# A change to a kernel

A Trainium2 kernel in raw Bass for eight cores. Each change is traced through the code before it is run; then its result is given, and at the end why.

## The inputs

From the reference program:

~~~python
kernel_name = 'mk_prb_d1_jaxref_r8_a3f553'
~~~

The reference program's inputs, by name, type and shape, before any split over the cores:

~~~text
L0_attn_hidden_states: float32 [2, 2048, 128]
L0_attn_Wqkv: float32 [128, 384]
L0_attn_bqkv: float32 [384]
L0_attn_Wout: float32 [128, 128]
L0_attn_bout: float32 [128]
L0_ffn_Wqkv: float32 [6, 128, 3072]
L0_ffn_q_scale: float32 [6, 64]
L0_ffn_k_scale: float32 [6, 64]
L0_ffn_Wo: float32 [6, 1024, 128]
L0_ffn_ln_g: float32 [6, 128]
L0_ffn_ln_b: float32 [6, 128]
L0_ffn_W1: float32 [6, 128, 682]
L0_ffn_b1: float32 [6, 682]
L0_ffn_W2: float32 [6, 341, 128]
L0_ffn_b2: float32 [6, 128]
~~~

## The kernel

This version passes the check below. Parts that the changes do not touch are left out, as marked.

~~~python
import math
from collections import namedtuple
from contextlib import ExitStack
import numpy as np
import concourse.bass as bass
from concourse import mybir
P = 128
BATCH, SEQ, D = 2, 2048, 128
DEPTH, HEADS, DH = 6, 16, 64
INNER = HEADS * DH
WIN = 32
WINS = P // WIN
HALF = DH // 2
QK_SCALE = 8.0
FF = int(D * 4 * 2 / 3)
FK = 3
FROWS = [P, P, FF - 2 * P]
NH, NDH, NM = 16, 8, 64
NL = SEQ // NM
PINV_ITERS = 6
PAIRS = NH // 2
EPS = 1e-5
CORES = 8
PER_BATCH = CORES // BATCH
REACH = 2 + WIN
SLAB_TILES = 5
SLAB = SLAB_TILES * P
HALO_TILES = 1
LOCAL = HALO_TILES + SLAB_TILES
OWN = -(-(SEQ - SLAB) // (PER_BATCH - 1))
assert OWN + REACH * (DEPTH - 1) <= SLAB
ENDS = [min(SLAB + i * OWN, SEQ) for i in range(PER_BATCH)]
# ... lines 33 to 36 left out
UH = HEADS // 2
# ... lines 38 to 44 left out
C_IDENT = C_ROT + 4 * LOCAL * DH
# ... lines 46 to 53 left out
TILES = [(layer, t) for layer in range(DEPTH) for t in range(0 if layer == 0 else HALO_TILES, LOCAL)]
FIRST = [TILES.index((layer, 0 if layer == 0 else HALO_TILES)) for layer in range(DEPTH)]
N_TILES = len(TILES)
N_UNITS = 2 * N_TILES
LAST_LAG = 8
# ... lines 59 to 62 left out
def constants(core):
    first = core % PER_BATCH == 0
    start = ENDS[core % PER_BATCH] - SLAB - HALO_TILES * P
    half = np.arange(0, DH, 2, dtype=np.float32)
# ... lines 67 to 92 left out
def after(eng, sem, n):
    if n >= 0:
        eng.wait_ge(sem, n + 1)
def run_steps(step, n_units, lag, unit, lead=0):
    for s in range(-lead, n_units + lag):
        step(lambda k: unit(s - k) if 0 <= s - k < n_units else None)
def attention_unit(g):
    n = g // 2
    return Unit(g, g % 2, n, n % 2, *TILES[n])
def plain_unit(g):
    return Unit(g, 0, g, g % 2, 0, g)
def final_unit(layer):
    return 2 * (FIRST[layer + 1] if layer + 1 < DEPTH else N_TILES) - 1 if layer >= 0 else -1
def program(nc, hid, slab, a_wqkv, a_bqkv, a_wout, a_bout, wqkv, q_scale, k_scale, wo, ln_g, ln_b, w1, b1, w2, b2,
# ... lines 107 to 109 left out
    ALU, ACT, AX = mybir.AluOpType, mybir.ActivationFunctionType, mybir.AxisListType
    ctx = ExitStack()
    with ctx:
        def sb(name, shape, dt=fp32, scope=ctx):
            return scope.enter_context(nc.sbuf_tensor(name, shape, dt))
        def sem(name):
            return ctx.enter_context(nc.semaphore(name))
        psum = ctx.enter_context(nc.psum_tensor("psum", [P, 8 * 512], fp32))
        bank = [psum[:, i * 512:(i + 1) * 512] for i in range(8)]
        xa = sb("xa", [P, LOCAL * P + 1])
        att = sb("att", [P, SLAB_TILES, D])
        consts = sb("consts", [P, C_MASK])
        rot = consts[:, C_ROT:C_IDENT].rearrange("p (k t d) -> p k t d", k=4, t=LOCAL)
        ident = consts[:, C_IDENT:C_IDENT + P]
# ... lines 124 to 130 left out
        x_in, c_in, m_in, p_in, s_init = sem("x_in"), sem("c_in"), sem("m_in"), sem("p_in"), sem("s_init")
        s_stat, s_ln, s_norm, s_tr, s_put, f_par = (sem(n) for n in ("s_stat", "s_ln", "s_norm", "s_tr", "s_put", "f_par"))
        def rows(h):
            return slice(64 * h, 64 * h + 64)
# ... lines 135 to 142 stand in the diff
        w_high, w_low, f_tab = (sem(n) for n in ("w_high", "w_low", "f_tab"))
        def load_wqkv(sp, layer, i):
            k = (PIECES * layer + i) % STAGES
# ... lines 146 to 157 stand in the diff
                last = nc.gpsimd.tensor_tensor(
                    tab[:, layer % 2, k, :, dst], rot[:, k, :, src * HALF:(src + 1) * HALF],
                    scales[:, k // 2, layer:layer + 1, dst].broadcast_to([P, LOCAL, HALF]), ALU.mult)
# ... lines 161 to 167 stand in the diff
            xq = sb("xq", [P, SLAB], scope=ny)
            xl = sb("xl", [P, NM], scope=ny)
            a_land, a_in = sem("a_land"), sem("a_in")
            aw = sb("aw", [P, 3 * D], scope=ny)
# ... lines 172 to 186 left out
            with ExitStack() as scope:
# ... lines 188 to 192 left out
                GROUPS = [(4 * i, 4) for i in range(CHUNKS)] + [(BT, 4), (BT + 4, LOCAL - 4)]
                BATCHES = [(0, 8), (8, LN_TILES)]
                STATS = 7
                x_first, x_zero, s_newton = sem("x_first"), sem("x_zero"), sem("s_newton")
                with nc.Block() as block:
                    @block.sync
                    def _(sp):
# ... lines 200 to 232 left out
                    def _(pool):
                        nc.gpsimd.memset(xa[64:P, 0:1], 0.0).then_inc(x_zero, 1)
                        pool.wait_ge(x_zero, 1)
                        nc.gpsimd.memset(par[:, :, :], 0.0).then_inc(f_par, 1)
                        for n in range(CHUNKS):
                            after(pool, a_kT, n)
                            c = slice(n * CHUNK, (n + 1) * CHUNK)
                            nc.gpsimd.tensor_tensor(kT_lo[:, c], kT[:, n % 2, :], kT_hi[:, c], ALU.subtract).then_inc(a_klo, 1)
                        pool.wait_ge(a_in, 64)
                        pool.wait_ge(s_init, 3)
                        nc.gpsimd.tensor_tensor(att[:, :, :], att[:, :, :], about[:, :].unsqueeze(1).broadcast_to([P, SLAB_TILES, D]),
                                                ALU.add).then_inc(a_bias, 1)
                    @block.vector
                    def _(dve):
                        mean, var, diff, r, sq = (small[:, k, :] for k in (0, 1, 2, 4, 5))
                        def moments(n):
                            first, end = BATCHES[n]
# ... lines 250 to 263 left out
                        def normalise(n):
                            first, end = BATCHES[n]
# ... lines 266 to 312 left out
                    def _(act):
# ... lines 314 to 320 left out
                        def put(n):
                            first, count = GROUPS[n]
# ... lines 323 to 334 left out
                        def step(at):
                            u = at(0)
                            if u:
                                after(act, a_k_mm, u.g)
                                after(act, a_klo, u.g - 2)
                                nc.scalar.activation(kT[:, u.slot, :], bank[2 + u.slot][:, :], ACT.Identity, bias=ab[:, 1:2])
                                nc.scalar.activation(kT_hi[:, u.n * CHUNK:(u.n + 1) * CHUNK], bank[2 + u.slot][:, :], ACT.Identity,
                                                     bias=ab[:, 1:2]).then_inc(a_kT, 1)
                                after(act, a_v_mm, u.g)
                                after(act, a_vtr, u.g - 2)
                                nc.scalar.activation(vTc[:, u.slot, :], bank[4 + u.slot][:, :], ACT.Identity,
                                                     bias=ab[:, 2:3]).then_inc(a_vT, 1)
                            u = at(1)
                            if u:
                                after(act, a_vtr, u.g)
                                nc.scalar.copy(vt[:, u.n * 4:u.n * 4 + 4, :], bank[6 + u.slot][:, :].rearrange("p (a c) -> p a c", a=4))\
                                    .then_inc(a_v, 1)
# ... lines 352 to 360 left out
                    def _(pe):
                        pe.wait_ge(c_in, 16)
                        def step(at):
                            u = at(0)
                            if u:
                                x = xb[:, u.n * CHUNK:(u.n + 1) * CHUNK]
                                after(pe, s_put, u.n)
                                after(pe, a_kT, u.g - 2)
                                nc.tensor.matmul(bank[2 + u.slot][:, :], aw[:, D:2 * D], x, start=True, stop=True).then_inc(a_k_mm, 1)
                                after(pe, a_vT, u.g - 2)
                                nc.tensor.matmul(bank[4 + u.slot][:, :], aw[:, 2 * D:3 * D], x, start=True, stop=True).then_inc(a_v_mm, 1)
                            u = at(1)
                            if u:
                                after(pe, a_vT, u.g)
                                after(pe, a_v, u.g - 2)
                                for j in range(4):
                                    last = nc.tensor.transpose(bank[6 + u.slot][:, j * P:(j + 1) * P], vTc[:, u.slot, j * P:(j + 1) * P], ident)
                                last.then_inc(a_vtr, 1)
# ... lines 379 to 403 left out
            with ExitStack() as inner:
# ... lines 405 to 411 left out
                pick = sb("pick", [P, 2, 2 * NDH], scope=inner)
                b_s, b_half, b_max, b_e, b_sum, b_rs, b_z, b_tr, b_u, b_zT, b_ztr, b_pick = (
                    sem(n) for n in ("b_s", "b_half", "b_max", "b_e", "b_sum", "b_rs", "b_z", "b_tr", "b_u", "b_zT", "b_ztr", "b_pick"))
                b_pT_act, b_pT_dve = sem("b_pT_act"), sem("b_pT_dve")
                with nc.Block() as block:
                    @block.gpsimd
                    def _(pool):
                        for k, v in enumerate((7.0, 15.0, 13.0)):
                            for h in range(2):
                                last = nc.gpsimd.tensor_scalar(idc[rows(h), k, :], ident[rows(h), rows(h)], v, None, ALU.mult)
                        last.then_inc(c_x, 1)
                    @block.vector
                    def _(dve):
# ... lines 425 to 430 stand in the diff
                            dve.wait_ge(c_x, 1)
                            dve.wait_ge(c_s, 1)
                            nc.vector.tensor_reduce(m2[:, :], s2, AX.X, ALU.max).then_inc(c_x, 1)
# ... lines 434 to 436 left out
                        def landmarks_norm():
                            dve.wait_ge(c_x, 4)
                            nc.vector.tensor_reduce(d2[:, :], e2[:, :, :], AX.X, ALU.add).then_inc(c_x, 1)
# ... lines 440 to 444 left out
                        def step(at):
# ... lines 446 to 486 left out
                    def _(act):
                        def step(at):
# ... lines 489 to 508 left out
                    def _(pe):
# ... lines 510 to 540 left out
                        def step(at):
# ... lines 542 to 574 left out
                        run_steps(step, PAIRS, 2, plain_unit)
            with ExitStack() as inner:
                x2T, viT, kvT, ti = (sb(n, [P, GR, PER, NM], scope=inner) for n in ("x2T", "viT", "kvT", "ti"))
# ... lines 578 to 584 stand in the diff
                    def product(out_bank, left_T, right, g):
                        for j in range(PER):
                            for h in range(2):
                                last = nc.tensor.matmul(out_bank[rows(h), j * NM:(j + 1) * NM], left_T[rows(h), g, j, :],
# ... lines 589 to 591 left out
                    def _(pe):
# ... lines 593 to 598 left out
                        for it in range(PINV_ITERS):
# ... lines 600 to 612 left out
                            for g in range(GR):
                                after(pe, i_t3, n + g)
                                product(bank[2 * g + 1], ti, v, g).then_inc(i_vn, 1)
# ... lines 616 to 620 left out
                        last.then_inc(y_mm_a, 1)
                    @block.sync
                    def _(sp):
                        for i in range(STAGES, PIECES):
# ... lines 625 to 631 stand in the diff
                            nc.gpsimd.tensor_copy(wqkv_hi[:, 0, c], stage[:, i % STAGES, :]).then_inc(w_high, 1)
                            pool.wait_ge(w_high, i + 1)
                            nc.gpsimd.tensor_tensor(wqkv_lo[:, 0, c], stage[:, i % STAGES, :], wqkv_hi[:, 0, c], ALU.subtract).then_inc(w_low, 1)
# ... lines 635 to 640 stand in the diff
                            n = GR * it
                            for k, (ready, done) in enumerate(((i_kv, i_t1), (i_a, i_t2), (i_b, i_t3))):
                                for g in range(GR):
                                    after(dve, ready, n + g)
                                    if k == 0:
                                        after(dve, i_vn, n + g - GR)
# ... lines 647 to 654 stand in the diff
                            after(act, c_xT, g)
                            nc.scalar.copy(x2T[:, g, :, :], lane(2 * g)).then_inc(i_v, 1)
                        for it in range(PINV_ITERS):
                            n = GR * it
                            for g in range(GR):
                                after(act, i_kvt, n + g)
                                nc.scalar.copy(kvT[:, g, :, :], lane(2 * g + 1)).then_inc(i_kvT, 1)
                            for g in range(GR):
                                after(act, i_vn, n + g)
                                nc.scalar.mul(viT[:, g, :, :], lane(2 * g + 1), 0.25).then_inc(i_v, 1)
        with ExitStack() as scope:
            def buf(name, shape, dt=fp32):
                return sb(name, shape, dt, scope)
# ... lines 668 to 672 left out
            rc, rs = (buf(n, [P, 2, 2, UH, 2, HALF]) for n in ("rc", "rs"))
# ... lines 674 to 682 left out
            oT = buf("oT", [P, 2, 2, 4, P])
            stats, mv, ve = buf("stats", [P, 2, 6]), buf("mv", [P, 2, 2]), buf("ve", [P, 2, 1])
            lv, v0, v1, vr = (buf(n, [P, 2, 1]) for n in ("lv", "v0", "v1", "vr"))
            xn = buf("xn", [P, P])
            xnT = buf("xnT", [P, P])
# ... lines 688 to 700 stand in the diff
            q_sq, k_sq, v_raw = sem("q_sq"), sem("k_sq"), sem("v_raw")
            ss_sum, ss_ready, ln_done, r0_ready = (sem(n) for n in ("ss_sum", "ss_ready", "ln_done", "r0_ready"))
            nt_sq, nt_half, r_ready = sem("nt_sq"), sem("nt_half"), sem("r_ready")
            q_used, k_used, rot_q, rot_k = sem("q_used"), sem("k_used"), sem("rot_q"), sem("rot_k")
            qn_ready, kn_ready, qT_mm, kT_mm = sem("qn_ready"), sem("kn_ready"), sem("qT_mm"), sem("kT_mm")
            qb_ready, halo_ready, kb_ready = sem("qb_ready"), sem("halo_ready"), sem("kb_ready")
            s_mm, max_done, sub_done, e_ready = (sem(n) for n in ("s_mm", "max_done", "sub_done", "e_ready"))
            den_done, rden_ready, p_ready = sem("den_done"), sem("rden_ready"), sem("p_ready")
            pT_mm, pT_ready, av_mm, oT_ready = (sem(n) for n in ("pT_mm", "pT_ready", "av_mm", "oT_ready"))
            y_mm, y_used = sem("y_mm"), sem("y_used")
            v2_ready = [sem("v2_ready0"), sem("v2_ready1")]
            v2_tail = sem("v2_tail")
            f1_mm, f1_stat, f1_mv, f1_ve, f1_ln, f1_r0, f1_nt, f1_r = (
                sem(n) for n in ("f1_mm", "f1_stat", "f1_mv", "f1_ve", "f1_ln", "f1_r0", "f1_nt", "f1_r"))
            f2_norm, f2_tr, f2_xT = (sem(n) for n in ("f2_norm", "f2_tr", "f2_xT"))
            f2_gate, f2_val, f2_gelu, f2_h, f2_y, f2_halo, f2_res = (
                sem(n) for n in ("f2_gate", "f2_val", "f2_gelu", "f2_h", "f2_y", "f2_halo", "f2_res"))
            bA, bT, bS, bX, bO, bY, bF = bank[0:2], bank[2], bank[3], bank[4], bank[5], bank[6], bank[7]
            s1 = psum[:, 0:NH * NM].rearrange("p (h m) -> p h m", m=NM)
            def before(n):
# ... lines 721 to 726 stand in the diff
                return u if u and u.half == 0 else None
# ... lines 728 to 741 stand in the diff
                                s = u.g - 2 * FIRST[layer - 1]
                                for i in range(PIECES):
                                    if max(0, 2 * FIRST[layer - 1] + i - 2) == u.g:
                                        load_wqkv(sp, layer, i)
                                if s == 9:
# ... lines 747 to 757 stand in the diff
                            after(sp, v_raw, u.g)
# ... lines 759 to 762 left out
                            for x in range(2):
                                tok, by_win = vtok[:, u.slot, x, :, :, :], v2[x * 64:x * 64 + 2 * WIN, u.slot, :, :, :, :]
                                sp.dma_start(by_win[WIN:2 * WIN, 0, :, :, :], tok[0:WIN, :, :, :]).then_inc(v2_ready[u.slot], 16)
# ... lines 766 to 772 stand in the diff
                    nc.gpsimd.memset(kb[:, :, :, P:P + WIN], 0.0).then_inc(init, 1)
                    def q_normal(u):
# ... lines 775 to 777 left out
                        nc.gpsimd.tensor_tensor(qkn[:, 0, :, :], rc[:, u.half, 0, :, :, :].rearrange("p h f d -> p h (f d)"),
                                                r[:, u.half, 0:UH].unsqueeze(2).broadcast_to([P, UH, DH]), ALU.mult).then_inc(qn_ready, 1)
# ... lines 780 to 813 left out
                    def p_normal(u):
                        after(pool, rden_ready, u.g)
                        nc.gpsimd.tensor_tensor(e[:, u.half, :, :], e[:, u.half, :, :],
                                                rden[:, u.half, :].unsqueeze(2).broadcast_to([P, UH, 2 * WIN]),
                                                ALU.mult).then_inc(p_ready, 1)
                    def own_normal(t):
# ... lines 820 to 826 stand in the diff
                        run(low_and_tables, at(0))
# ... lines 828 to 835 stand in the diff
                        after(act, f2_gate, u.n)
                        after(act, f2_h, u.n - 1)
                        for k in range(FK):
# ... lines 839 to 913 left out
                    def v_copy(u):
# ... lines 915 to 917 left out
                            act.wait_ge(v2_ready[u.slot], V2_TILE * (u.n // 2))
# ... lines 919 to 936 stand in the diff
                        run(q_square, at(0))
                        run(exponent, at(2))
                        run(k_square, at(0))
                        run(x_high, first_half(at(-1)))
                        run(q_copy, at(1))
                        run(xn_copy, tile(at(7)))
                        run(p_copy, at(3))
                        run(k_copy, at(1))
                        run(ffn_root, tile(at(6)))
# ... lines 946 to 955 stand in the diff
                    def add_to_stream(source, t, done, scalar, op0):
                        for h in range(2):
                            dst = xa[rows(h), t * P + h:(t + 1) * P + h]
# ... lines 959 to 962 left out
                    nc.vector.tensor_tensor(par_halo[:, :], par[:, 0, B_B2:B_B2 + 1], earlier, ALU.mult).then_inc(f2_halo, 1)
# ... lines 964 to 1009 left out
                    def ffn_add(v):
# ... lines 1011 to 1013 left out
                        if v.n < HALO_TILES:
                            add_to_stream(y2, v.t, f2_halo, earlier, ALU.mult)
                            dve.wait_ge(f2_halo, 2)
                            for h in range(2):
                                dst = xa[rows(h), v.t * P + h:(v.t + 1) * P + h]
# ... lines 1019 to 1034 left out
                    def attention_add(u):
# ... lines 1036 to 1038 left out
                        else:
                            for h in range(2):
                                dst = xa[rows(h), u.t * P + h:(u.t + 1) * P + h]
# ... lines 1042 to 1053 left out
                    def newton(u, f):
# ... lines 1055 to 1067 left out
                        if f:
                            after(dve, f1_nt, 2 * f.n)
                            nc.vector.scalar_tensor_tensor(out=v1[:, i, :], in0=v1[:, i, :], scalar=-0.5, in1=ve[:, i, :], op0=ALU.mult,
                                                           op1=ALU.mult).then_inc(f1_nt, 1)
                        if u:
# ... lines 1073 to 1075 left out
                            nc.vector.scalar_tensor_tensor(out=r[:, h, :], in0=r1[:, :], scalar=1.5, in1=r0[:, h, :],
                                                           op0=ALU.add, op1=ALU.mult).then_inc(r_ready, 1)
                        if f:
# ... lines 1079 to 1091 stand in the diff
                            .then_inc(d_sub, 1)
                    def own_denominators(t):
# ... lines 1094 to 1103 stand in the diff
                        run(ffn_aggregate, tile(at(6)))
                        run(subtract, at(2))
                        run(ffn_normal, tile(at(7)))
                        run(ffn_variance, tile(at(6)))
                        run(ffn_add, tile(at(8)))
                        run(q_rotate, at(0))
                        run(squares, at(0))
                        run(denominators, at(2))
                        run(attention_add, tile(at(5)))
                        run(reciprocals, at(2))
# ... lines 1114 to 1123 stand in the diff
                        c, lb = slice(first + u.half * UW, first + (u.half + 1) * UW), u.layer % 2
# ... lines 1125 to 1134 left out
                    def k_turn(u):
                        after(pe, kn_ready, u.g)
                        after(pe, qb_ready, u.g)
                        for c in range(UP):
                            last = nc.tensor.transpose(bT[:, c * P:(c + 1) * P], qkn[:, 1, 2 * c:2 * c + 2, :].rearrange("p a d -> p (a d)"), ident)
                        last.then_inc(kT_mm, 1)
                    def v_project(u):
                        after(pe, q_used, u.g)
                        project(u, bA[0][:, :], 2 * INNER, v_mm)
                    def gate(u):
                        pe.wait_ge(w1_in, 16 * (u.layer + 1))
                        after(pe, f2_xT, u.n)
                        after(pe, pT_ready, min(u.g + 4, N_UNITS - 1))
                        up(u, bX, FF, f2_gate)
                    def scores(u):
# ... lines 1150 to 1153 left out
                        for c in range(UP):
                            for w in range(WINS):
                                i = ((c // 2 * 2 + w // 2) * 2 + c % 2) * 2 * WIN
                                for a in range(2):
                                    at_row = (w % 2 * 2 + a) * WIN
                                    last = nc.tensor.matmul(
                                        bS[at_row:at_row + WIN, i:i + 2 * WIN], qb[rows(a), c, w * WIN:(w + 1) * WIN],
                                        kb[rows(a), u.half, c, w * WIN:w * WIN + 2 * WIN], start=False, stop=True, skip_group_check=True)
                        last.then_inc(s_mm, 1)
                    def value(u):
                        pe.wait_ge(w1_in, 16 * (u.layer + 1))
                        after(pe, f2_xT, u.n)
                        after(pe, oT_ready, min(u.g + 3, N_UNITS - 1))
                        up(u, bO, 0, f2_val)
                    def x_turn(u):
                        after(pe, y_used, u.n)
                        after(pe, f2_xT, u.n - 1)
                        nc.tensor.transpose(bF[:, 0:P], xa[:, u.t * P:(u.t + 1) * P], ident).then_inc(f1_mm, 1)
# ... lines 1172 to 1177 left out
                    def q_project(u):
                        if u.half == 0:
                            pe.wait_ge(w_low, pieces_done(u.layer))
                            after(pe, xs_low, u.n)
                        after(pe, v_raw, u.g - 1)
                        project(u, bA[0][:, :], 0, q_mm)
                    def ffn_out(u):
                        pe.wait_ge(w2_in, 32 * (u.layer + 1))
                        after(pe, f2_h, u.n)
# ... lines 1187 to 1196 stand in the diff
                            after(pe, f2_gelu, (u.g - 5) // 2)
                        for i in range(4):
                            last = nc.tensor.transpose(bX[:, i * P:(i + 1) * P], e[:, u.half, 2 * i:2 * i + 2, :].rearrange("p a d -> p (a d)"), ident)
                        last.then_inc(pT_mm, 1)
                    def xn_turn(u):
                        after(pe, f2_norm, u.n)
                        nc.tensor.transpose(bF[:, P:2 * P], xn[:, :], ident).then_inc(f2_tr, 1)
                    def q_turn(u):
                        after(pe, qn_ready, u.g)
                        after(pe, kb_ready, u.g - 1)
                        for c in range(UP):
# ... lines 1208 to 1213 stand in the diff
                        pe.wait_ge(v2_tail, V2_TAIL * (u.n + 1))
# ... lines 1215 to 1218 left out
                        for a in range(2):
                            for w in range(WINS):
                                for h in range(2):
                                    last = nc.tensor.matmul(
                                        by_pair[rows(h), a, :, w, :], v2[:, u.slot, w, u.half, a * 2 + h, :],
                                        pT[:, u.half, a * 2 + w // 2, w % 2 * 2 + h, :, :], start=True, stop=True)
                        last.then_inc(av_mm, 1)
                    def project_out(u):
                        pe.wait_ge(wo_in, 16 * (u.layer + 1))
                        after(pe, oT_ready, u.g)
                        if u.half == 0:
# ... lines 1230 to 1239 stand in the diff
                        after(pe, d_sub, t - 1)
                        for c in range(2):
# ... lines 1242 to 1267 stand in the diff
                        run(scores, at(2))
                        run(value, tile(at(8)))
                        run(x_turn, tile(at(6)))
                        run(k_project, at(0))
                        run(q_project, at(0))
                        run(ffn_out, tile(at(8)))
                        run(p_turn, at(3))
                        run(xn_turn, tile(at(7)))
# ... lines 1276 to 1307 stand in the diff
    import concourse.bacc as bacc
# ... lines 1309 to 1315 left out
shared["L0_ffn_Wo"].reshape(DEPTH, HEADS // 2, P, D).transpose(0, 2, 1, 3))
    in_maps = []
    for core in range(CORES):
        batch, end = x[core // PER_BATCH], ENDS[core % PER_BATCH]
        start = end - SLAB - HALO_TILES * P
        before = np.zeros((max(-start, 0), D), x.dtype)
# ... lines 1322 to 1330 left out
    for core in range(CORES):
        i = core % PER_BATCH
        own = ENDS[i] - (ENDS[i - 1] if i else 0)
        parts.append(r.results[core]["out_x"][SLAB - own:])
    return np.concatenate(parts).reshape(BATCH, SEQ, D)
~~~

## The check

Each version is built for the chip and then run in the instruction-level simulator with its race detector on. The run must end, and the outputs must be finite and agree with the reference within bounds. A version can fail by a data race, a semaphore race, a deadlock, NaN or inf, wrong values, a read of memory that it has not written, or a refusal by the build. The simulator fills memory that was never written with NaN and refuses most reads of bytes that still belong to an earlier tile.

## Change 1, to the kernel above

~~~diff
--- before.py
+++ after.py
@@ -135,8 +135,8 @@
         stage = sb("stage", [P, STAGES, PIECE])
         wqkv_hi, wqkv_lo = sb("wqkv_hi", [P, 2, 3 * INNER], part), sb("wqkv_lo", [P, 2, 3 * INNER], part)
         w1_sb = sb("w1_sb", [P, 2, 2 * FF])
-        w2_sb = sb("w2_sb", [P, FK, D])
-        wo_sb = sb("wo_sb", [P, HEADS // 2, D])
+        w2_sb = sb("w2_sb", [P, 2, FK, D])
+        wo_sb = sb("wo_sb", [P, 2, HEADS // 2, D])
         tab = sb("tab", [P, 2, 4, LOCAL, DH])
         w_in = [sem(f"w_in{k}") for k in range(STAGES)]
         wo_in, w1_in, w2_in = sem("wo_in"), sem("w1_in"), sem("w2_in")
@@ -146,12 +146,12 @@
             after(sp, w_low, PIECES * layer + i - STAGES)
             sp.dma_start(stage[:, k, :], wqkv[layer, :, i * PIECE:(i + 1) * PIECE]).then_inc(w_in[k], 16)
         def load_wo(sp, layer):
-            sp.dma_start(wo_sb[:, :, :], wo[layer, :, :, :]).then_inc(wo_in, 16)
+            sp.dma_start(wo_sb[:, layer % 2, :, :], wo[layer, :, :, :]).then_inc(wo_in, 16)
         def load_w1(sp, layer):
             sp.dma_start(w1_sb[:, layer % 2, :], w1[layer, :, :]).then_inc(w1_in, 16)
         def load_w2(sp, layer):
-            sp.dma_start(w2_sb[:, 0:2, :], w2[layer, 0:2 * P, :].rearrange("(c p) n -> p c n", p=P)).then_inc(w2_in, 16)
-            sp.dma_start(w2_sb[0:FROWS[2], 2, :], w2[layer, 2 * P:FF, :]).then_inc(w2_in, 16)
+            sp.dma_start(w2_sb[:, layer % 2, 0:2, :], w2[layer, 0:2 * P, :].rearrange("(c p) n -> p c n", p=P)).then_inc(w2_in, 16)
+            sp.dma_start(w2_sb[0:FROWS[2], layer % 2, 2, :], w2[layer, 2 * P:FF, :]).then_inc(w2_in, 16)
         def make_table(layer, k):
             for hf in range(2):
                 dst, src = slice(hf * HALF, (hf + 1) * HALF), (hf + k) % 2
@@ -161,7 +161,10 @@
             last.then_inc(f_tab, 1)
         qTa = sb("qTa", [P, SLAB])
         klb = sb("klb", [P, NH, NM])
-        yp = sb("yp", [P, PAIRS, P + 2 * NDH])
+        yb, yT = sb("yb", [P, P]), sb("yT", [P, P])
+        yw = sb("yw", [P, PAIRS, D])
+        parity = sb("parity", [P, 2])
+        wout2 = sb("wout2", [P, 2, D])
         awout = sb("awout", [P, D])
         with ExitStack() as ny:
             xb = sb("xb", [P, SEQ], scope=ny)
@@ -425,6 +428,8 @@
                         s2 = bank[7][:, 0:PAIRS * NM].rearrange("p (n m) -> p n m", m=NM)
                         nc.vector.tensor_reduce(pick[:, :, :], ident.rearrange("p (g a c) -> p a c g", g=4, a=2), AX.X, ALU.add)\
                             .then_inc(b_pick, 1)
+                        dve.wait_ge(b_pick, 1)
+                        nc.vector.tensor_reduce(parity[:, :], pick[:, :, :], AX.X, ALU.add)
                         nc.vector.tensor_tensor(klb[:, :, :], kl[:, :].unsqueeze(1).broadcast_to([P, NH, NM]),
                                                 consts[:, C_HEAD:C_HEAD + NH].unsqueeze(2).broadcast_to([P, NH, NM]), ALU.mult)
                         def landmarks_max():
@@ -578,7 +583,7 @@
                 c_xT = sem("c_xT")
                 i_v, i_kv, i_kvt, i_kvT, i_t1, i_a, i_t2, i_b, i_t3, i_vn = (
                     sem(n) for n in ("i_v", "i_kv", "i_kvt", "i_kvT", "i_t1", "i_a", "i_t2", "i_b", "i_t3", "i_vn"))
-                y_mm_a, y_zero = sem("y_mm_a"), sem("y_zero")
+                y_mm_a = sem("y_mm_a")
                 with nc.Block() as block:
                     def lane(b):
                         return bank[b][:, 0:PER * NM].rearrange("p (j c) -> p j c", j=PER)
@@ -625,7 +630,6 @@
                             load_wqkv(sp, 0, i)
                     @block.gpsimd
                     def _(pool):
-                        nc.gpsimd.memset(yp[:, :, :], 0.0).then_inc(y_zero, 1)
                         for i in range(PIECES):
                             c = slice(i * PIECE, (i + 1) * PIECE)
                             pool.wait_ge(w_in[i % STAGES], 16 * (i // STAGES + 1))
@@ -635,6 +639,8 @@
                         pool.wait_ge(p_in, 16 * N_LOADS)
                         for k in range(4):
                             make_table(0, k)
+                        for a in range(2):
+                            nc.gpsimd.tensor_scalar(wout2[:, a, :], awout[:, :], parity[:, a:a + 1], None, ALU.mult)
                     @block.vector
                     def _(dve):
                         for it in range(PINV_ITERS):
@@ -647,8 +653,7 @@
                                     nc.vector.tensor_tensor(ti[:, g, :, :], idc[:, k, :].unsqueeze(1).broadcast_to([P, PER, NM]),
                                                             lane(2 * g), ALU.subtract).then_inc(done, 1)
                         dve.wait_ge(y_mm_a, 1)
-                        dve.wait_ge(y_zero, 1)
-                        nc.vector.tensor_copy(yp[:, :, 0:2 * NDH], bank[0][:, 0:PAIRS * 2 * NDH].rearrange("p (n c) -> p n c", c=2 * NDH))
+                        nc.vector.tensor_copy(yb[:, :], bank[0][:, 0:PAIRS * 2 * NDH])
                     @block.scalar
                     def _(act):
                         for g in range(GR):
@@ -688,13 +693,13 @@
             ge = buf("ge", [P, FK, P])
             hb = buf("hb", [P, FK, P])
             TABLE_AT = {1: (0,), 8: (1,), 9: (2, 3)}
-            OWN_START = N_UNITS
             p1 = buf("p1", [P, 2, NH, NM])
-            p1T = buf("p1T", [P, PAIRS, P])
-            oTa = buf("oTa", [P, P])
+            p1T = rc[:, :, :, :, :, :].rearrange("p a b h f d -> p (a b h f d)").rearrange("p (s n c) -> p s n c", s=2, n=PAIRS)
             m1, d1, rd1 = buf("m1", [P, NH]), buf("d1", [P, NH]), buf("rd1", [P, 2, NH])
-            d_s, d_max, d_sub, d_e, d_sum, d_rd, d_n, d_tr, d_pT, d_o, d_oT, d_y, d_add = (sem(n) for n in (
-                "d_s", "d_max", "d_sub", "d_e", "d_sum", "d_rd", "d_n", "d_tr", "d_pT", "d_o", "d_oT", "d_y", "d_add"))
+            d_s, d_max, d_sub, d_e, d_sum, d_rd, d_n, d_tr, d_pT, d_o, d_add = (sem(n) for n in (
+                "d_s", "d_max", "d_sub", "d_e", "d_sum", "d_rd", "d_n", "d_tr", "d_pT", "d_o", "d_add"))
+            y_tr, y_T, y_fold, y_ready = sem("y_tr"), sem("y_T"), sem("y_fold"), sem("y_ready")
+            fin_mm, fin_add, fin_out = sem("fin_mm"), sem("fin_add"), sem("fin_out")
             init, zeros = sem("init"), sem("zeros")
             xs_high, xs_low = sem("xs_high"), sem("xs_low")
             q_mm, k_mm, v_mm = sem("q_mm"), sem("k_mm"), sem("v_mm")
@@ -721,6 +726,8 @@
                 return TILES.index((TILES[n][0] - 1, TILES[n][1]))
             def pieces_done(layer):
                 return PIECES * (layer + 1)
+            def spare(b, t):
+                return b[:, (2 + t % 2) * P:(3 + t % 2) * P]
             def tile(u):
                 return u if u and u.half == 1 else None
             def first_half(u):
@@ -728,14 +735,13 @@
             def run(block, u):
                 if u is not None:
                     block(u)
-            def pipeline(step):
-                for s in range(-1, N_UNITS + LAST_LAG):
-                    step(lambda k: attention_unit(s - k) if 0 <= s - k < N_UNITS else None,
-                         lambda k: s - k - OWN_START if 0 <= s - k - OWN_START < SLAB_TILES else None)
+            def pipeline(step, first, end):
+                for s in range(first, end):
+                    step(lambda k: attention_unit(s - k) if 0 <= s - k < N_UNITS else None)
             with nc.Block() as block:
                 @block.sync
                 def _(sp):
-                    def step(at, own):
+                    def step(at):
                         u = at(0)
                         if u:
                             for layer in range(1, DEPTH):
@@ -747,11 +753,9 @@
                                     after(sp, f2_gate, final_unit(layer - 2) // 2)
                                     after(sp, f2_val, final_unit(layer - 2) // 2)
                                     load_w1(sp, layer)
-                                if u.g == 2 * FIRST[layer] + 4:
-                                    after(sp, y_mm, FIRST[layer] - 1)
+                                    after(sp, y_mm, final_unit(layer - 2) // 2)
                                     load_wo(sp, layer)
-                                if u.g == 2 * FIRST[layer] + 8:
-                                    after(sp, f2_y, FIRST[layer] - 1)
+                                    after(sp, f2_y, final_unit(layer - 2) // 2)
                                     load_w2(sp, layer)
                         if u and u.half == 1:
                             sp.wait_ge(init, 1)
@@ -766,7 +770,11 @@
                                 for w in range(1, WINS):
                                     sp.dma_start(by_win[:, w, :, :, :], tok[(w - 1) * WIN:(w + 1) * WIN, :, :, :])\
                                         .then_inc(v2_ready[u.slot], 16)
-                    pipeline(step)
+                    pipeline(step, -1, N_UNITS)
+                    for t in range(SLAB_TILES):
+                        after(sp, fin_add, t)
+                        sp.dma_start(out[t * P:(t + 1) * P, :], att[:, t, :]).then_inc(fin_out, 16)
+                    sp.wait_ge(fin_out, 16 * SLAB_TILES)
                 @block.gpsimd
                 def _(pool):
                     nc.gpsimd.memset(vtok[:, 1, :, :, :, :], 0.0)
@@ -820,7 +828,7 @@
                         after(pool, d_rd, t)
                         nc.gpsimd.tensor_tensor(p1[:, t % 2, :, :], p1[:, t % 2, :, :],
                                                 rd1[:, t % 2, :].unsqueeze(2).broadcast_to([P, NH, NM]), ALU.mult).then_inc(d_n, 1)
-                    def step(at, own):
+                    def step(at):
                         run(q_normal, at(1))
                         run(k_sine, at(1))
                         run(k_normal, at(1))
@@ -828,8 +836,10 @@
                         run(q_sine, at(0))
                         run(x_low, first_half(at(-1)))
                         run(p_normal, at(2))
-                        run(own_normal, own(1))
-                    pipeline(step)
+                    pipeline(step, -1, N_UNITS)
+                    pipeline(step, N_UNITS, N_UNITS + LAST_LAG + 1)
+                    for t in range(SLAB_TILES):
+                        own_normal(t)
                 @block.scalar
                 def _(act):
                     def gelu(u):
@@ -919,18 +929,21 @@
                         if u.n >= 1:
                             act.wait_ge(v2_tail, V2_TAIL * u.n)
                         nc.scalar.copy(vtok[:, u.slot, :, u.half, :, :], bA[0][:, :].rearrange("p (x c d) -> p x c d", x=2, d=DH)).then_inc(v_raw, 1)
-                    def own_o_copy(t):
-                        after(act, d_o, t)
-                        after(act, d_y, t - 1)
-                        nc.scalar.copy(oTa[:, :], bT[:, 0:P]).then_inc(d_oT, 1)
+                    def y_copy():
+                        act.wait_ge(y_tr, 1)
+                        nc.scalar.copy(yT[:, :], bX[:, 0:P]).then_inc(y_T, 1)
+                    def y_fold_copy():
+                        act.wait_ge(y_fold, 1)
+                        folded = psum[:, 4 * 512:8 * 512].rearrange("p (b c) -> p b c", b=4)[:, :, P:3 * P]
+                        nc.scalar.copy(yw[:, :, :].rearrange("p (b a) c -> p b (a c)", b=4), folded).then_inc(y_ready, 1)
                     def own_exponent(t):
                         after(act, d_sub, t)
                         nc.scalar.activation(p1[:, t % 2, :, :], p1[:, t % 2, :, :], ACT.Exp).then_inc(d_e, 1)
                     def own_p_copy(t):
                         after(act, d_tr, t)
-                        after(act, d_o, t - 1)
-                        nc.scalar.copy(p1T[:, :, :], psum[:, 2 * 512:4 * 512].rearrange("p (n c) -> p n c", n=PAIRS)).then_inc(d_pT, 1)
-                    def step(at, own):
+                        after(act, d_o, t - 2)
+                        nc.scalar.copy(p1T[:, t % 2, :, :], psum[:, 2 * 512:4 * 512].rearrange("p (n c) -> p n c", n=PAIRS)).then_inc(d_pT, 1)
+                    def step(at):
                         run(gelu, tile(at(8)))
                         run(w_high_part, at(0))
                         run(k_halo, at(1))
@@ -946,10 +959,14 @@
                         run(o_copy, at(4))
                         run(qk_root, at(0))
                         run(v_copy, at(0))
-                        run(own_o_copy, own(2))
-                        run(own_exponent, own(0))
-                        run(own_p_copy, own(1))
-                    pipeline(step)
+                    y_copy()
+                    pipeline(step, -1, 1)
+                    y_fold_copy()
+                    pipeline(step, 1, N_UNITS)
+                    pipeline(step, N_UNITS, N_UNITS + LAST_LAG + 1)
+                    for t in range(SLAB_TILES):
+                        own_exponent(t)
+                        own_p_copy(t)
                 @block.vector
                 def _(dve):
                     s_view = bS[:, :].rearrange("p (h c) -> p h c", c=2 * WIN)
@@ -1079,13 +1096,11 @@
                             after(dve, f1_nt, 2 * f.n + 1)
                             nc.vector.scalar_tensor_tensor(out=vr[:, i, :], in0=v1[:, i, :], scalar=1.5, in1=v0[:, i, :], op0=ALU.add,
                                                            op1=ALU.mult).then_inc(f1_r, 1)
-                    def own_add(t):
-                        after(dve, d_y, t)
-                        nc.vector.tensor_tensor(att[:, t, :], bS[:, 0:D], att[:, t, :], ALU.add).then_inc(d_add, 1)
-                    def own_subtract(t):
+                    def own_maximum(t):
                         after(dve, d_s, t)
                         after(dve, d_sub, t - 1)
                         nc.vector.tensor_reduce(m1[:, :], s1, AX.X, ALU.max).then_inc(d_max, 1)
+                    def own_subtract(t):
                         after(dve, d_max, t)
                         after(dve, d_tr, t - 2)
                         nc.vector.tensor_tensor(p1[:, t % 2, :, :], s1, m1[:, :].unsqueeze(2).broadcast_to([P, NH, NM]), ALU.subtract)\
@@ -1094,10 +1109,18 @@
                         after(dve, d_e, t)
                         after(dve, d_rd, t - 1)
                         nc.vector.tensor_reduce(d1[:, :], p1[:, t % 2, :, :], AX.X, ALU.add).then_inc(d_sum, 1)
+                    def own_reciprocals(t):
                         after(dve, d_sum, t)
                         after(dve, d_n, t - 2)
                         nc.vector.reciprocal(rd1[:, t % 2, :], d1[:, :]).then_inc(d_rd, 1)
-                    def step(at, own):
+                    def own_add(t):
+                        after(dve, d_o, t)
+                        nc.vector.tensor_tensor(att[:, t, :], spare(bF, t), att[:, t, :], ALU.add).then_inc(d_add, 1)
+                    def fin_add_x(t):
+                        after(dve, fin_mm, t)
+                        after(dve, d_add, t)
+                        nc.vector.tensor_tensor(att[:, t, :], spare(bY, t), att[:, t, :], ALU.add).then_inc(fin_add, 1)
+                    def step(at):
                         run(maximum, at(2))
                         run(hidden, tile(at(8)))
                         run(ffn_moments, tile(at(6)))
@@ -1114,10 +1137,16 @@
                         run(guard, at(0))
                         run(k_rotate, at(0))
                         newton(at(0), tile(at(6)))
-                        run(own_add, own(2))
-                        run(own_subtract, own(0))
-                        run(own_denominators, own(0))
-                    pipeline(step)
+                    pipeline(step, -1, N_UNITS)
+                    pipeline(step, N_UNITS, N_UNITS + LAST_LAG + 1)
+                    for t in range(SLAB_TILES):
+                        own_maximum(t)
+                        own_subtract(t)
+                        own_denominators(t)
+                        own_reciprocals(t)
+                        own_add(t)
+                    for t in range(SLAB_TILES):
+                        fin_add_x(t)
                 @block.tensor
                 def _(pe):
                     def project(u, out_bank, first, done):
@@ -1187,10 +1216,11 @@
                         after(pe, y_used, min(u.n + 1, N_TILES - 1))
                         after(pe, f2_res, u.n - 1)
                         for k in range(FK):
-                            last = nc.tensor.matmul(bY[:, P:2 * P], w2_sb[0:FROWS[k], k, :], hb[0:FROWS[k], k, :],
+                            last = nc.tensor.matmul(bY[:, P:2 * P], w2_sb[0:FROWS[k], u.layer % 2, k, :], hb[0:FROWS[k], k, :],
                                                     start=(k == 0), stop=(k == FK - 1))
                         last.then_inc(f2_y, 1)
                     def p_turn(u):
+                        pe.wait_ge(y_ready, 1)
                         after(pe, p_ready, u.g)
                         after(pe, pT_ready, u.g - 1)
                         if u.half == 0:
@@ -1208,6 +1238,7 @@
                             last = nc.tensor.transpose(bT[:, c * P:(c + 1) * P], qkn[:, 0, 2 * c:2 * c + 2, :].rearrange("p a d -> p (a d)"), ident)
                         last.then_inc(qT_mm, 1)
                     def weighted(u):
+                        pe.wait_ge(y_ready, 1)
                         pe.wait_ge(zeros, 1)
                         after(pe, pT_ready, u.g)
                         pe.wait_ge(v2_ready[u.slot], V2_TILE * (u.n // 2 + 1))
@@ -1230,10 +1261,19 @@
                             after(pe, y_used, u.n - 1)
                             after(pe, f2_res, u.n - 2)
                         for c in range(4):
-                            last = nc.tensor.matmul(bY[:, 0:P], wo_sb[:, u.half * 4 + c, :], oT[:, u.slot, u.half, c, :],
+                            last = nc.tensor.matmul(bY[:, 0:P], wo_sb[:, u.layer % 2, u.half * 4 + c, :], oT[:, u.slot, u.half, c, :],
                                                     start=(u.half == 0 and c == 0), stop=(u.half == 1 and c == 3))
                         if u.half == 1:
                             last.then_inc(y_mm, 1)
+                    def y_turn():
+                        nc.tensor.transpose(bX[:, 0:P], yb[:, :], ident).then_inc(y_tr, 1)
+                    def y_folds():
+                        pe.wait_ge(y_T, 1)
+                        for i in range(4):
+                            r = slice(32 * i, 32 * i + 32)
+                            last = nc.tensor.matmul(bank[4 + i][:, P:3 * P], yT[r, :],
+                                                    wout2[r, :, :].rearrange("p a d -> p (a d)"), start=True, stop=True)
+                        last.then_inc(y_fold, 1)
                     def own_scores(t):
                         after(pe, v_raw, N_UNITS - 1)
                         after(pe, k_used, N_UNITS - 1)
@@ -1242,26 +1282,30 @@
                             last = nc.tensor.matmul(bA[c][:, :], qTa[:, t * P:(t + 1) * P],
                                                     klb[:, c * UH:(c + 1) * UH, :].rearrange("p h m -> p (h m)"), start=True, stop=True)
                         last.then_inc(d_s, 1)
-                    def own_project(t):
-                        after(pe, d_oT, t)
-                        nc.tensor.matmul(bS[:, 0:D], oTa[:, :], awout[:, :], start=True, stop=True).then_inc(d_y, 1)
                     def own_turn(t):
                         after(pe, kb_ready, N_UNITS - 1)
                         after(pe, sub_done, N_UNITS - 1)
-                        after(pe, d_oT, t - 1)
-                        after(pe, d_add, t - 1)
+                        after(pe, d_pT, t - 1)
                         after(pe, d_n, t)
                         for c in range(PAIRS):
                             last = nc.tensor.transpose(psum[:, 2 * 512 + c * P:2 * 512 + (c + 1) * P],
                                                        p1[:, t % 2, 2 * c:2 * c + 2, :].rearrange("p h m -> p (h m)"), ident)
                         last.then_inc(d_tr, 1)
                     def own_weighted(t):
+                        pe.wait_ge(y_ready, 1)
                         after(pe, d_pT, t)
+                        after(pe, d_add, t - 2)
                         for c in range(PAIRS):
-                            last = nc.tensor.matmul(bT[:, 0:P], yp[:, :, :].rearrange("p n c -> p (n c)")[:, c * P:(c + 1) * P], p1T[:, c, :],
-                                                    start=(c == 0), stop=(c == PAIRS - 1))
+                            last = nc.tensor.matmul(spare(bF, t), p1T[:, t % 2, c, :], yw[:, c, :], start=(c == 0), stop=(c == PAIRS - 1))
                         last.then_inc(d_o, 1)
-                    def step(at, own):
+                    def fin_turn(t):
+                        after(pe, f2_res, FIRST[DEPTH - 1] + t)
+                        after(pe, fin_add, t - 2)
+                        for h in range(2):
+                            at = (HALO_TILES + t) * P + h
+                            last = nc.tensor.transpose(spare(bY, t)[:, 64 * h:64 * h + 64], xa[rows(h), at:at + P], ident[rows(h), rows(h)])
+                        last.then_inc(fin_mm, 1)
+                    def step(at):
                         run(k_turn, at(2))
                         run(v_project, at(1))
                         run(gate, tile(at(8)))
@@ -1276,32 +1320,17 @@
                         run(q_turn, at(1))
                         run(weighted, at(4))
                         run(project_out, at(5))
-                        run(own_scores, own(0))
-                        run(own_project, own(2))
-                        run(own_turn, own(1))
-                        run(own_weighted, own(1))
-                    pipeline(step)
-            fin_mm, fin_add, fin_out = sem("fin_mm"), sem("fin_add"), sem("fin_out")
-            with nc.Block() as block:
-                @block.tensor
-                def _(pe):
-                    for h in range(2):
-                        for t in range(SLAB_TILES):
-                            at = (HALO_TILES + t) * P + h
-                            last = nc.tensor.transpose(bank[h][:, 64 * t:64 * t + 64], xa[rows(h), at:at + P], ident[rows(h), rows(h)])
-                        last.then_inc(fin_mm, 1)
-                @block.vector
-                def _(dve):
-                    for h in range(2):
-                        after(dve, fin_mm, h)
-                        dst = att[:, :, 64 * h:64 * h + 64]
-                        nc.vector.tensor_tensor(dst, bank[h][:, 0:SLAB_TILES * 64].rearrange("p (t d) -> p t d", d=64), dst, ALU.add)\
-                            .then_inc(fin_add, 1)
-                @block.sync
-                def _(sp):
-                    after(sp, fin_add, 1)
-                    sp.dma_start(out.rearrange("(n p) d -> p n d", p=P), att[:, :, :]).then_inc(fin_out, 16)
-                    sp.wait_ge(fin_out, 16)
+                    y_turn()
+                    pipeline(step, -1, 1)
+                    y_folds()
+                    pipeline(step, 1, N_UNITS)
+                    pipeline(step, N_UNITS, N_UNITS + LAST_LAG + 1)
+                    for t in range(SLAB_TILES):
+                        own_scores(t)
+                        own_turn(t)
+                        own_weighted(t)
+                    for t in range(SLAB_TILES):
+                        fin_turn(t)
 _SHARED = ["L0_attn_Wqkv", "L0_attn_bqkv", "L0_attn_Wout", "L0_attn_bout", "L0_ffn_Wqkv", "L0_ffn_q_scale", "L0_ffn_k_scale",
            "L0_ffn_Wo", "L0_ffn_ln_g", "L0_ffn_ln_b", "L0_ffn_W1", "L0_ffn_b1", "L0_ffn_W2", "L0_ffn_b2"]
 def kernel(**inputs):
~~~

### Trace

1. Hunks in diff order.
- `w2_sb`, `wo_sb` gain a layer slot; their loads index `layer % 2`.
- `yp` goes; `yb`, `yT`, `yw`, `parity`, `wout2` come.
- DVE computes `parity` from `pick`.
- `y_zero` and the memset go; Pool builds `wout2`; DVE copies bank 0 to `yb`.
- `p1T` becomes a view of `rc`; `oTa`, `d_oT`, `d_y` go; `y_*` and `fin_*` semaphores come.
- `spare(b, t)` names columns 256-383 or 384-511 of a bank; `pipeline` takes a range.
- SP loads wo and w2 at `s == 9`, and stores the output per tile.
- Pool, ACT, DVE and PE run their `own_*` work after the pipeline.
- ACT gains `y_copy`, `y_fold_copy`; PE gains `y_turn`, `y_folds` (banks 4-7).
- `own_weighted` writes `spare(bF, t)`; `fin_turn` writes `spare(bY, t)`; the separate final block goes.

2. Weights. At unit 2·FIRST[layer-1]+9, SP waits `y_mm` and `f2_y` at `final_unit(layer - 2) // 2`. For layer 1 this is -1//2 = -1, so there is no wait and slot 1 is fresh. For layer 2 it is FIRST[1]-1, the last layer-0 tile, whose slot 0 is being replaced. That tile's `ffn_out` runs at lag 8, step 2·FIRST[1]+7, before unit +9, so nothing is circular. Readers use `u.layer % 2` and wait for 16 or 32 per layer. Closed.

3. Parity. `pick[p, a, c]` sums over g the identity viewed as (g a c), with c = 16, so `parity[p, a]` is 1 exactly where (p // 16) % 2 = a. DVE waits `b_pick` 1 before reading `pick`, which covers the same-engine dependence. Pool reads `parity` and `awout` in a later block. The load of `awout` is in lines left out.

4. Folded weights. The old `yp` had row pitch 144 and was read in slices of 128, so pair c sat at columns 16c of slice c. Thus the old product used `y` of pair c against rows 16c to 16c+15 of `awout`. In the new form `yT[32i:32i+32]` holds pairs 2i and 2i+1, and `wout2[r, a]` masks one of them. Bank 4+i columns 128-383 then hold (a, d), which `"p (b a) c -> p b (a c)"` puts at pair 2i+a. The widths are 256 columns, within one bank. The four matmuls come from row tiles 0, 32, 64 and 96, each in its own bank. The values agree.

5. Does the start deadlock? PE: `y_turn`, steps -1 and 0, then `y_folds`, which waits `y_T`. ACT did `y_copy` first, so `y_T` arrives. ACT step 0 holds `v_copy(at(0))`, presumably needing unit 0's `v_project`, which PE runs at step 1, after `y_folds`. `y_folds` waits nothing of ACT's step 0, so PE gets there, ACT finishes step 0 and does `y_fold_copy`. The first writers of bX and bO, `p_turn` and `weighted`, wait `y_ready`; the bY and bF writers come later on PE. No cycle.

6. The `rc` view. `rc` has 2·2·8·2·32 = 2048 floats; `p1T` needs 2·8·128 = 2048. ACT's first write waits `d_tr`, after PE has waited for the last `qn_ready` and `kn_ready`, so Pool's printed `rc` read is finished. Closed.

7. The own loops, t = 0. PE `own_scores` → DVE maximum, subtract → ACT exponent → DVE sum, reciprocal → Pool `own_normal` → PE `own_turn` → ACT `own_p_copy` → PE `own_weighted` → DVE `own_add`. Each wait has an earlier producer. The extra trip s = N_UNITS+8 has no unit. At t = 1, `own_weighted` waits only `d_add` of -1, yet shares bF with `own_add(0)`. DVE is in order and `own_subtract(1)` follows `own_add(0)`; `own_weighted(1)` depends through `d_sub`, `d_e`, `d_rd`, `d_n`, `d_tr`, `d_pT` on it. So that bank is serial.

8. The final loop has no such chain. PE:
`after(pe, fin_add, t - 2)` and two transposes into `spare(bY, t)`; DVE: `after(dve, fin_mm, t)` then a read of `spare(bY, t)`.
Trip 0: no `fin_add` wait; columns 256-383 of bank 6 are written, `fin_mm` = 1.
Trip 1: t-2 = -1, no wait; columns 384-511 of bank 6 are written.
DVE `fin_add_x(0)` needs only `fin_mm` ≥ 1 and reads bank 6, all 128 partitions.
Trip 2 waits `fin_add` ≥ 1, which `fin_add_x(0)` gives; PE then writes bank 6 while DVE goes straight to `fin_add_x(1)`, since `fin_mm` is already 2. Trip 4 waits `fin_add` ≥ 3 and is beside `fin_add_x(3)`.

9. Do disjoint columns save it? The Trainium skill's PSUM page says a TensorE write and a VectorE read on the same bank and quadrant at once collide, including on disjoint columns, and that guarding must be by bank and quadrant. Both accesses cover all four quadrants of bank 6. Could `f2_res` order them? `f2_res` at FIRST[5]+t was met before the own loop ended, so it orders nothing here. `d_add` on DVE's side only holds DVE until its own earlier add. No edge remains between `fin_turn(t+1)` and `fin_add_x(t)`.

10. Does the older code rely on column separation in bY? `project_out` writes columns 0-127 but waits `f2_res` of u.n-2, and `ffn_out` writes 128-255 but waits `y_used` of u.n+1. These waits exclude the other column range's reader as well, so the passing pipeline keeps the bank exclusive. The new loop drops that.

11. A second problem in the same lines: `xa[rows(h), at:at + P]` starts at partition 0 for h = 0 and 64 for h = 1, so the two transposes use different row tiles. Both write partitions 0-127 of bank 6. The removed block wrote `bank[h]`, separate banks. The skill says different row tiles must not access one bank × quadrant together, and nothing but queue order separates them.

12. Remaining: `fin_add_x` waits `d_add` before rereading `att`; SP waits `fin_add` t before each store, and 16·5 = 80 at the end. Shapes are [128, 128]. In the last scope, growth of about 11.5 KiB is offset by about 9 KiB removed; the total cannot be formed.

13. Ranking: arithmetic, deadlock and aliasing close. The unordered PE write and DVE read of bank 6 from step 8 stands on essentially every schedule, with the row-tile overlap of step 11 beside it. The forecast is a PSUM bank conflict in the final loop, provided the detector judges by bank as the chip does.

Verdict before the run: it fails with a data race (chance of passing: 25 in 100).

### Result

The version failed with a semaphore race.

~~~text
SemaphoreRace: PE (I-10948) waits for semaphore $117 w2_in >= 32, which can be met by SP (I-81) (incremented it to 32) and also by SP (I-2245) (incremented it to 64): on hardware the wait may pass after either.
~~~

## Trying a fix

PE's wait in `ffn_out` for `w2_in` >= 32 is for layer 0, whose two loads bring the count to 32. The layer-1 loads bring it to 64. The change moved them from unit 2·FIRST[1]+8, after `f2_y`, to unit 9, where `final_unit(-1) // 2` is -1 and nothing is waited for. At that unit SP last waited for `v_raw` of unit 7, which PE's step 8 feeds, while the first `ffn_out` is in step 9. Layers 2 and up repeat this, because the wait reaches back two layers. The second slot protects bytes, not the count. A repair must order the new increments after the counted ones. Waiting on SP for `w2_in` >= 32·layer does so and keeps the early prefetch. `wo_in` and `w1_in` are loaded the same way, so they get the same guard; `w1_in` passed before, so this is only a precaution there.

~~~diff
--- before.py
+++ after.py
@@ -753,8 +753,11 @@
                                     after(sp, f2_gate, final_unit(layer - 2) // 2)
                                     after(sp, f2_val, final_unit(layer - 2) // 2)
+                                    sp.wait_ge(w1_in, 16 * layer)
                                     load_w1(sp, layer)
                                     after(sp, y_mm, final_unit(layer - 2) // 2)
+                                    sp.wait_ge(wo_in, 16 * layer)
                                     load_wo(sp, layer)
                                     after(sp, f2_y, final_unit(layer - 2) // 2)
+                                    sp.wait_ge(w2_in, 32 * layer)
                                     load_w2(sp, layer)
                         if u and u.half == 1:
~~~

Each new wait asks for the full count of the loads already issued for earlier layers, which complete without help from a compute engine, so no cycle arises. The next increments then follow every counted one. The remaining risk is what this message hid: the last loop's PE writes and DVE reads in bank 6, and its two row tiles there, which the check may judge by bank. Passing is somewhat more likely than not. Chance of passing: 64 in 100.

The patched version failed with a data race.

~~~text
PsumBankConflict: PSUM bank conflict (core 0): PE WRITE(psum) and the earlier PE WRITE(psum) both use PSUM bank 6, partitions 0-31, and nothing orders them: the earlier instruction is PE instruction #5955 and engine PE is only synchronized with PE instructions through #5946. PSUM collision: two Tensor Engine matmuls from different row tiles (stationary operands at SBUF partitions 0 and 64, tiling mode 64x128) write the same PSUM bank quadrant (partitions 0-127 and 0-127) without ordering. The PE array runs different row tiles of one tiling mode concurrently; on trn2 this is NRT error 1004 (PSUM_COLLISION) at 4 or more fp32 columns per matmul and silently wrong sums at 1-2 columns. Order the two with a semaphore wait, or put them on different banks. (neuron-cc's scheduler fences such pairs, in a pass concourse does not run; Tile serializes the accesses to each PSUM bank.)
[cut]
~~~

### A second try, on top of the first

The `w2_in` race is gone; the run now shows the bank fault it hid, which step 11 of the trace found. In `fin_turn` the two transposes take `xa[rows(h), at:at + P]` at partitions 0 and 64, the message's two row tiles in mode 64x128, and both write `spare(bY, t)`, bank 6. The message is cut at its end. The change caused it by replacing the old `bank[h]`. Step 8's overlap stands on the same lines: `fin_turn(t + 1)` may write bank 6 while `fin_add_x(t)` reads it. A repair needs a bank per half and per parity of t. Banks 0 to 3 serve: their last reads, by `own_subtract(4)` and `own_p_copy(4)`, precede PE's waits for `d_n` and `d_pT`. Bank 7 would not, since `own_add(4)` may still read it.

~~~diff
--- before.py
+++ after.py
@@ -1123,5 +1123,8 @@
                         after(dve, fin_mm, t)
                         after(dve, d_add, t)
-                        nc.vector.tensor_tensor(att[:, t, :], spare(bY, t), att[:, t, :], ALU.add).then_inc(fin_add, 1)
+                        first = 2 * (t % 2)
+                        halves = psum[:, first * 512:(first + 2) * 512].rearrange("p (h c) -> p h c", h=2)[:, :, 0:64]
+                        dst = att[:, t, :].rearrange("p (h d) -> p h d", h=2)
+                        nc.vector.tensor_tensor(dst, halves, dst, ALU.add).then_inc(fin_add, 1)
                     def step(at):
                         run(maximum, at(2))
@@ -1307,5 +1310,5 @@
                         for h in range(2):
                             at = (HALO_TILES + t) * P + h
-                            last = nc.tensor.transpose(spare(bY, t)[:, 64 * h:64 * h + 64], xa[rows(h), at:at + P], ident[rows(h), rows(h)])
+                            last = nc.tensor.transpose(bank[2 * (t % 2) + h][:, 0:64], xa[rows(h), at:at + P], ident[rows(h), rows(h)])
                         last.then_inc(fin_mm, 1)
                     def step(at):
~~~

Row tile 0 now writes only banks 0 and 2, row tile 64 only banks 1 and 3. DVE reads one pair while PE may fill the other, and the wait for `fin_add` at t-2 frees exactly the pair that is rewritten. The views are both [128, 2, 64], so values stay the same. What remains is a fault behind the cut message, or one in left-out lines; the printed chains show none, so a pass is likely. Chance of passing: 84 in 100.

The patched version passed the check.

The runs confirm that the `w2_in` race and the row-tile conflict are gone; no printed message reports step 8's overlap, and the patched version was not run on a chip. The patch cures both faults. The `wo_in` guard adds order not needed: `project_out` already waits before `v_raw` of unit 7. Given up is overlap between successive layers' weight loads. "A repair needs a bank per half and per parity of t" is false: two banks with `after(pe, fin_add, t - 1)` would do. "A repair must order the new increments after the counted ones" is too strict: ordering them after the waits in `ffn_out` would also do, as the removed `f2_y` wait did.

## Why change 1 failed

An increment that a wait did not count, but that could stand in for one it counted, is safe only if it is ordered after that wait, or after the increments that the wait counted. The removed `after(sp, f2_y, FIRST[layer] - 1)` gave the first order, since `f2_y` comes after the wait in `ffn_out`.

The second fault's rule is the skill's, on its PSUM page: different row tiles of one tiling mode must not write one bank and quadrant without ordering, and queue order on PE is not enough. The removed block gave each half its own `bank[h]`.

A chip could be harmed (not run): the Trainium skill's DMA page says engine completions of a later DMA can fill the count of an earlier one still in flight on the same semaphore. That would need layer 0's load to be still landing.

The trace in hindsight. Step 2 went wrong. It wrote "For layer 1 this is -1//2 = -1, so there is no wait and slot 1 is fresh", and closed on the bytes alone. It assumed that a second slot makes an early load safe, and never asked which increments could satisfy `w2_in` ≥ 32. Unit 9 for SP, the lag of `ffn_out`, and the deleted `f2_y` wait were all printed.

Step 11 was right: once the first fault was mended, the run reported its two row tiles in bank 6. Step 8's PE write beside a DVE read rests on the same page of the skill, but no printed message reports it; the patched version removes both. Step 13 put step 8's conflict first and the row tiles beside it, and left out the fault that was reported first.

Why the similar `w1_in` wait is not reported is not settled in print.

To carry over. When a buffer is doubled and the load's wait is moved back by one use, check the completion semaphore on every trip too, the first included: if the next slot's load is ordered neither after the earlier slot's wait nor after the increments which that wait counts, a shared count no longer tells the loads apart.
